# A change to a kernel

A Trainium2 kernel in Tile for eight cores. Each change is traced through the code before it is run; then its result is given, and at the end why.

## The reference

~~~python
import numpy as np
import jax
import jax.numpy as jnp
def _softmax(x, axis=-1):
    return jax.nn.softmax(x, axis=axis)
def _gelu(x):
    return jax.nn.gelu(x, approximate=True)
def _silu(x):
    return jax.nn.silu(x)
def _sigmoid(x):
    return jax.nn.sigmoid(x)
def _layernorm(x, axis=-1, eps=1e-05):
    m = jnp.mean(x, axis=axis, keepdims=True)
    v = jnp.var(x, axis=axis, keepdims=True)
    return (x - m) / jnp.sqrt(v + eps)
def _scatter_add(tgt, idx, src, axis=0):
    return tgt.at[idx].add(src)
def _segment_sum(src, seg, n):
    return jax.ops.segment_sum(src, seg, n)
kernel_name = 'mk_xattn_ffn_d1_seqx_r4_c7e211'
def setup_float32(seed: int=0):
    np.random.seed(seed)
    _w = jnp.asarray
    def _rec_inputs():
        import jax
        import jax.numpy as jnp
        _rk = jax.random.key(0)
        x = -0.0005207 + 1.001 * jax.random.normal(jax.random.fold_in(_rk, 1), (4, 512, 1024), jnp.float32)
        _lenS = 512 - jax.random.randint(jax.random.fold_in(_rk, 7), (4,), 0, max(1, 512 // 4) + 1, jnp.int32)
        _lenS2 = 64 - jax.random.randint(jax.random.fold_in(_rk, 8), (4,), 0, max(1, 64 // 4) + 1, jnp.int32)
        _ctx_4096P = jax.random.normal(jax.random.fold_in(_rk, 11), (4, 16, 1024), jnp.float32)
        _ctx_4096c = jax.random.dirichlet(jax.random.fold_in(_rk, 511), 0.3 * jnp.ones((16,), jnp.float32), (4, 64))
        _ctx_4096t = jnp.einsum('bsk,bkd->bsd', _ctx_4096c, _ctx_4096P)
        _ctx_4096t = _ctx_4096t * jax.lax.rsqrt(jnp.mean(jnp.square(_ctx_4096t)) + 1e-12) * 0.953939
        ctx_4096 = -0.00010331 + 0.999899 * (_ctx_4096t + 0.3 * jax.random.normal(jax.random.fold_in(_rk, 611), (4, 64, 1024), jnp.float32))
        return (x, ctx_4096)
    x, ctx_4096 = _rec_inputs()
    def _L0_xattn_setup():
        import jax, jax.numpy as jnp
        import numpy as np
        B, Q, D = (8, 64, 1024)
        CTX = 1024
        H, KV, HD = (16, 4, 96)
        G = H // KV
        key = jax.random.key(0)
        ks = jax.random.split(key, 6)
        s = 0.02
        return {'latents': jax.random.normal(ks[0], (B, Q, D), jnp.float32), 'context': jax.random.normal(ks[1], (B, CTX, D), jnp.float32), 'Wq': jax.random.normal(ks[2], (H * HD, D), jnp.float32) * s, 'Wk': jax.random.normal(ks[3], (KV * HD, D), jnp.float32) * s, 'Wv': jax.random.normal(ks[4], (KV * HD, D), jnp.float32) * s, 'Wo': jax.random.normal(ks[5], (D, H * HD), jnp.float32) * s}
    _L0_xattn_all = _L0_xattn_setup()
    _L0_xattn_in = {k: v for k, v in _L0_xattn_all.items() if k in ('Wq', 'Wk', 'Wv', 'Wo')}
    del _L0_xattn_all
    def _L0_ffn_setup():
        import jax, jax.numpy as jnp
        import numpy as np
        HIDDEN = 1024
        INTER = 2752
        B, S = (2, 512)
        QMAX = 127.0
        def fake_quant(t, axis):
            s = jnp.max(jnp.abs(t), axis=axis, keepdims=True) / QMAX
            s = jnp.maximum(s, 1e-08)
            q = jnp.clip(jnp.round(t / s), -QMAX - 1.0, QMAX) * s
            return t + jax.lax.stop_gradient(q - t)
        def qlinear(x, w):
            xq = fake_quant(x, axis=-1)
            wq = fake_quant(w, axis=1)
            return jnp.einsum('bsh,oh->bso', xq, wq)
        key = jax.random.key(0)
        k0, k1, k2, k3 = jax.random.split(key, 4)
        x = jax.random.normal(k0, (B, S, HIDDEN), dtype=jnp.float32)
        sc_h = 1.0 / np.sqrt(HIDDEN)
        sc_i = 1.0 / np.sqrt(INTER)
        w_gate = jax.random.normal(k1, (INTER, HIDDEN), dtype=jnp.float32) * sc_h
        w_up = jax.random.normal(k2, (INTER, HIDDEN), dtype=jnp.float32) * sc_h
        w_down = jax.random.normal(k3, (HIDDEN, INTER), dtype=jnp.float32) * sc_i
        return {'x': x, 'w_gate': w_gate, 'w_up': w_up, 'w_down': w_down}
    _L0_ffn_all = _L0_ffn_setup()
    _L0_ffn_in = {k: v for k, v in _L0_ffn_all.items() if k in ('w_gate', 'w_up', 'w_down')}
    del _L0_ffn_all
    return {'x': x, 'ctx_4096': ctx_4096, 'L0_xattn_Wq': _L0_xattn_in['Wq'], 'L0_xattn_Wk': _L0_xattn_in['Wk'], 'L0_xattn_Wv': _L0_xattn_in['Wv'], 'L0_xattn_Wo': _L0_xattn_in['Wo'], 'L0_ffn_w_gate': _L0_ffn_in['w_gate'], 'L0_ffn_w_up': _L0_ffn_in['w_up'], 'L0_ffn_w_down': _L0_ffn_in['w_down']}
def reference_float32(x, ctx_4096, L0_xattn_Wq, L0_xattn_Wk, L0_xattn_Wv, L0_xattn_Wo, L0_ffn_w_gate, L0_ffn_w_up, L0_ffn_w_down):
    import jax
    import jax.numpy as jnp
    def _L0_xattn_ref(latents, context, Wq, Wk, Wv, Wo):
        import jax, jax.numpy as jnp
        import numpy as np
        B, Q, D = (8, 64, 1024)
        CTX = 1024
        H, KV, HD = (16, 4, 96)
        G = H // KV
        b, q_len, _ = latents.shape
        hidden = jnp.concatenate([context, latents], axis=1)
        s_len = hidden.shape[1]
        q = (latents @ Wq.T).reshape(b, q_len, H, HD)
        k = (hidden @ Wk.T).reshape(b, s_len, KV, HD)
        v = (hidden @ Wv.T).reshape(b, s_len, KV, HD)
        q = q.transpose(0, 2, 1, 3).reshape(b, KV, G, q_len, HD)
        k = k.transpose(0, 2, 1, 3)
        v = v.transpose(0, 2, 1, 3)
        scale = 1.0 / jnp.sqrt(jnp.asarray(HD, q.dtype))
        scores = jnp.einsum('bkgqd,bksd->bkgqs', q, k) * scale
        attn = jax.nn.softmax(scores.astype(jnp.float32), axis=-1).astype(q.dtype)
        out = jnp.einsum('bkgqs,bksd->bkgqd', attn, v)
        out = out.reshape(b, H, q_len, HD).transpose(0, 2, 1, 3).reshape(b, q_len, H * HD)
        return out @ Wo.T
    def _L0_ffn_ref(x, w_gate, w_up, w_down):
        import jax, jax.numpy as jnp
        import numpy as np
        HIDDEN = 1024
        INTER = 2752
        B, S = (2, 512)
        QMAX = 127.0
        def fake_quant(t, axis):
            s = jnp.max(jnp.abs(t), axis=axis, keepdims=True) / QMAX
            s = jnp.maximum(s, 1e-08)
            q = jnp.clip(jnp.round(t / s), -QMAX - 1.0, QMAX) * s
            return t + jax.lax.stop_gradient(q - t)
        def qlinear(x, w):
            xq = fake_quant(x, axis=-1)
            wq = fake_quant(w, axis=1)
            return jnp.einsum('bsh,oh->bso', xq, wq)
        gate = qlinear(x, w_gate)
        up = qlinear(x, w_up)
        h = jax.nn.silu(gate) * up
        return qlinear(h, w_down)
    x = x + _L0_xattn_ref(_layernorm(x, axis=-1), ctx_4096, L0_xattn_Wq, L0_xattn_Wk, L0_xattn_Wv, L0_xattn_Wo)
    x = x + _L0_ffn_ref(_layernorm(x, axis=-1), L0_ffn_w_gate, L0_ffn_w_up, L0_ffn_w_down)
    return x
_drawn_inputs = setup_float32
def setup_float32(seed=0):
    import zlib
    import numpy as np
    out = dict(_drawn_inputs(seed))
    spreads = {}
    factors = {}
    for name, (base, spread) in spreads.items():
        noise = np.random.default_rng([zlib.crc32(name.encode()), seed]).standard_normal(out[name].shape)
        drawn = base * np.exp(spread * noise) if base else spread * noise
        out[name] = jnp.asarray(drawn.astype(out[name].dtype))
    for name, factor in factors.items():
        out[name] = (out[name] * factor).astype(out[name].dtype)
    return out
def setup_inputs():
    return {k: jnp.asarray(v).astype(jnp.bfloat16) for k, v in setup_float32(0).items()}
def reference(**inputs):
    out = reference_float32(**{k: v.astype(jnp.float32) for k, v in inputs.items()})
    return jax.tree.map(lambda v: v.astype(jnp.bfloat16), out)
~~~

## The kernel

This version passes the check below.

~~~python
from contextlib import ExitStack
from concourse import mybir, bass
from concourse.masks import make_identity
from concourse.libnrt import PhysicalAddress, get_dma_mask_from_physical, logical_to_physical_core_id
BF = mybir.dt.bfloat16
F32 = mybir.dt.float32
I8 = mybir.dt.int8
ALU = mybir.AluOpType
AF = mybir.ActivationFunctionType
X = mybir.AxisListType.X
POOL = mybir.EngineType.Pool
SCALE = 96.0 ** -0.5
GROUPS = [list(range(8))]
def input_shard_spec():
    eight = ("core_a", "core_b", "hbm")
    return {
        "x": (("core_a", "core_b"), None, None),
        "ctx_4096": (("core_a", "core_b"), None, None),
        "L0_xattn_Wq": ("hbm", None),
        "L0_xattn_Wk": ("hbm", None),
        "L0_xattn_Wv": ("hbm", None),
        "L0_xattn_Wo": (eight, None),
        "L0_ffn_w_gate": (eight, None),
        "L0_ffn_w_up": (eight, None),
        "L0_ffn_w_down": (eight, None),
    }
def kernel(tc, ins, outs):
    nc = tc.nc
    out = outs[0]
    x, ctx = ins["x"], ins["ctx_4096"]
    Wq, Wk, Wv, Wo = (ins["L0_xattn_" + n] for n in ("Wq", "Wk", "Wv", "Wo"))
    Wg, Wu, Wd = (ins["L0_ffn_w_" + n] for n in ("gate", "up", "down"))
    V, S, G, T = nc.vector, nc.scalar, nc.gpsimd, nc.tensor
    es = ExitStack()
    P0 = es.enter_context(tc.sbuf_pool(name="p0", bufs=1))
    idt = P0.tile([128, 128], BF, name="idt")
    make_identity(nc, idt[:])
    half = P0.tile([128, 1], F32, name="half")
    G.memset(half[:], -0.5)
    gu_all = [P0.tile([128, 8, 8, 344], BF, name="gu_all%d" % i) for i in range(2)]
    x1 = [P0.tile([128, 1024], F32, name="x1_%d" % c) for c in range(2)]
    xqT = [P0.tile([128, 8, 128], BF, name="xqT%d" % c) for c in range(2)]
    sx = [P0.tile([128, 1], F32, name="sx%d" % c) for c in range(2)]
    wsend = [P0.tile([128, 2752], BF, name="ws%d" % i) for i in range(2)]
    dsend = P0.tile([128, 22, 128], BF, name="dsend")
    def ln_stats(pool, src):
        st = pool.tile([128, 12], F32, name="bnst", bufs=3)
        mv = pool.tile([128, 4], F32, name="bnmv", bufs=4)
        V.bn_stats(st[:, 0:6], src[:, 0:512])
        V.bn_stats(st[:, 6:12], src[:, 512:1024])
        V.bn_aggr(mv[:, 0:2], st[:])
        V.tensor_scalar(mv[:, 2:3], mv[:, 1:2], 1e-5, None, ALU.add)
        G.tensor_tensor(mv[:, 3:4], mv[:, 2:3], half[:], ALU.pow)
        return mv
    def ln_norm(mv, src, dst):
        V.tensor_scalar(dst, src, mv[:, 0:1], mv[:, 3:4], ALU.subtract, ALU.mult)
    def absmax_scale(pool, am, s):
        n = s.shape[0]
        inv = pool.tile([128, 1], F32, name="inv", bufs=4)
        V.tensor_scalar(s, am, 1.0 / 127.0, 1e-8, ALU.mult, ALU.max)
        V.reciprocal(inv[0:n, :], s)
        return inv[0:n, :]
    def copy(eng, dst, src):
        if eng == "s":
            S.copy(dst, src)
        else:
            V.tensor_copy(dst, src)
    ae = ExitStack()
    A = ae.enter_context(tc.sbuf_pool(name="att", bufs=1))
    wo_all = A.tile([128, 8, 12, 128], BF, name="wo_all")
    aorecv = [A.tile([128, 1536], BF, name="aorecv%d" % c) for c in range(2)]
    wosend = A.tile([128, 12, 128], BF, name="wosend")
    qT = A.tile([128, 8, 512], BF, name="qT")
    kT = A.tile([128, 2, 576], BF, name="kT")
    v = A.tile([128, 4, 2, 98], BF, name="v")
    vc = A.tile([128, 2, 2, 98], BF, name="vc")
    kTc = A.tile([128, 2, 2, 128], BF, name="kTc")
    ones = A.tile([128, 128], BF, name="ones")
    aq = A.tile([128, 8], F32, name="aq")
    ak = A.tile([128, 2], F32, name="ak")
    xo = A.tile([128, 2, 1024], BF, name="xo")
    ee = ExitStack()
    e2 = ExitStack()
    E2 = e2.enter_context(tc.sbuf_pool(name="early2", bufs=1, side="right"))
    L1 = e2.enter_context(tc.sbuf_pool(name="loop", bufs=1, side="right"))
    E = ee.enter_context(tc.sbuf_pool(name="early", bufs=1, side="right"))
    aos = L1.tile([128, 3072], BF, name="aos")
    aosend = [aos[:, q * 768:(q + 1) * 768] for q in range(4)]
    atb = [L1.tile([128, 1024], BF, name="at%d" % i) for i in range(3)]
    nmz = [L1.tile([128, 4, 97], BF, name="nmz%d" % i) for i in range(2)]
    pe1 = ExitStack()
    PE1 = pe1.enter_context(tc.psum_pool(name="ps1", bufs=1))
    pid = nc.sync.partition_id()
    G.memset(vc[:], 0.0)
    G.memset(vc[0:64, 0, :, 96:97], 1.0)
    G.memset(vc[64:128, 1, :, 96:97], 1.0)
    G.memset(v[:, :, :, 96:97], 1.0)
    G.memset(dsend[:, 21, :], 0.0)
    V.memset(qT[96:97], 0.0)
    scratch = gu_all[1][:].rearrange("p r k o -> p (r k o)")
    def slot(i):
        return scratch[:, i * 1024:(i + 1) * 1024]
    def load(a, *parts):
        for (r0, n, w, src) in parts:
            nc.sync.dma_start(out=a[r0:r0 + n, 0:w], in_=src)
        return a
    def bank():
        return PE1.tile([128, 512], F32, name="bk", bufs=8)
    def transpose_blocks(mk, src, rows, dst, ncol=8, evict="s"):
        t = mk()[:].bitcast(BF).rearrange("p (k r) -> p k r", k=8)
        for k in range(ncol):
            T.transpose(t[:, k, 0:rows], src[0:rows, k * 128:(k + 1) * 128], idt[0:rows, 0:rows])
        copy(evict, dst, t[:, 0:ncol, 0:rows])
    xnT = E.tile([128, 8, 640], BF, name="xnT")
    wkT = aos[:, 0:1536].rearrange("p (k r) -> p k r", k=8)
    wvT = aos[:, 1536:3072].rearrange("p (k r) -> p k r", k=8)
    xt, wkv, wq = {}, {}, {}
    def load_x(t):
        xt[t] = load(slot(t), (0, 128, 1024, x[0, t * 128:(t + 1) * 128, :]))
    def load_kv(i, g):
        wkv[2 * i + g] = load(slot(5 + 2 * i + g), (0, 96, 1024, (Wk, Wv)[i][g * 96:(g + 1) * 96, :]))
    def load_q(i):
        g, j = i // 3, i % 3
        r0 = (4 * g + 3) * 96 + 32 * j
        wq[i] = load(slot(9 + i), (0, 96, 1024, Wq[(4 * g + j) * 96:(4 * g + j + 1) * 96, :]), (96, 32, 1024, Wq[r0:r0 + 32, :]))
    gu_nat = [[scratch[:, 16896 + t * 1024:17920 + t * 1024] for t in range(3)],
              [scratch[:, 19968:20992]] + [t[:] for t in atb[1:]]]
    dn_nat = E2.tile([128, 2752], BF, name="dn")
    wo_nat = scratch[:, 15360:16896]
    def load_gu(wi, t):
        load(gu_nat[wi][t], (0, 128 if t < 2 else 88, 1024, (Wg, Wu)[wi][t * 128:min(344, t * 128 + 128), :]))
    load_x(0)
    load_kv(0, 0)
    load_x(1)
    load_kv(0, 1)
    load_x(2)
    load_q(0)
    load_x(3)
    cx = load(slot(4), (0, 64, 1024, ctx[0]), (64, 64, 1024, ctx[0]))
    load_gu(0, 0)
    load_q(1)
    load_gu(0, 1)
    load_kv(1, 0)
    load_gu(0, 2)
    load_kv(1, 1)
    load(wo_nat, (0, 128, 1536, Wo[:, :]))
    load_q(2)
    load_gu(1, 0)
    load_q(3)
    load_gu(1, 1)
    load_gu(1, 2)
    load_q(4)
    load_q(5)
    load(dn_nat, (0, 128, 2752, Wd[:, :]))
    for c in range(2):
        nc.sync.dma_start(out=xo[:, c, :], in_=x[0, bass.ds((pid % 2) * 128 + c * 256, 128), :])
    def x_trans(t):
        transpose_blocks(bank, xt[t], 128, xnT[:, :, t * 128:(t + 1) * 128], evict="sssv"[t])
    def prep_kv(i, wT, ev):
        for g in range(2):
            transpose_blocks(bank, wkv[2 * i + g], 96, wT[:, :, g * 96:(g + 1) * 96], evict=ev)
    wqT = {}
    wq_store = [xqT[0][:], xqT[1][:], x1[0][:].bitcast(BF)[:, 0:1024].rearrange("p (k r) -> p k r", k=8),
                x1[1][:].bitcast(BF)[:, 0:1024].rearrange("p (k r) -> p k r", k=8)]
    def wq_trans(i):
        wqT[i] = wq_store[i % 4]
        transpose_blocks(bank, wq[i], 128, wqT[i], evict="s")
    qps = {}
    def q_proj(i, mk=None, ks=(0, 8)):
        g, j = i // 3, i % 3
        if ks[0] == 0:
            qps[i] = (mk or bank)()
        ps = qps[i]
        for k in range(*ks):
            T.matmul(ps[:], lhsT=wqT[i][:, k, :], rhs=xnT[:, k, 0:512], start=k == 0, stop=k == 7)
        if ks[1] < 8:
            return
        S.activation(qT[0:96, 4 * g + j, :], ps[0:96, :], AF.Copy, scale=SCALE)
        V.tensor_scalar(qT[32 * j:32 * j + 32, 4 * g + 3, :], ps[96:128, :], SCALE, None, ALU.mult)
        for hd in ((4 * g + j,) if j < 2 else (4 * g + 2, 4 * g + 3)):
            absmax(aq[0:96, hd:hd + 1], qT[0:96, hd, :])
    def absmax(dst, src):
        V.tensor_reduce(out=dst, in_=src, axis=X, op=ALU.max, apply_absolute_value=True)
    psc = []
    def k_proj(g):
        if g == 0:
            psc.append(bank())
        ps = bank()
        lt = [wkT[:, k, g * 96:g * 96 + 96] for k in range(8)]
        for k in range(8):
            T.matmul(ps[0:96, :], lhsT=lt[k], rhs=xnT[:, k, 0:512], start=k == 0, stop=k == 7)
        for k in range(8):
            T.matmul(psc[0][0:96, g * 64:g * 64 + 64], lhsT=lt[k], rhs=xnT[:, k, 512:576], start=k == 0, stop=k == 7)
        V.tensor_copy(kT[0:96, g, 0:512], ps[0:96, :])
        if g == 1:
            kc = psc[0][0:96, 0:128].rearrange("p (g n) -> p g n", g=2)
            V.tensor_copy(kT[0:96, :, 512:576], kc)
            for e in range(2):
                S.copy(kTc[0:96, :, e, 64 * e:64 * e + 64], kc)
            for h in range(2):
                absmax(ak[0:96, h:h + 1], kT[0:96, h, :])
    def v_proj(t):
        ps = bank()
        for k in range(8):
            T.matmul(ps[:, 0:192], lhsT=xnT[:, k, t * 128:(t + 1) * 128], rhs=wvT[:, k, :], start=k == 0, stop=k == 7)
        pv = ps[:, 0:192].rearrange("p (g d) -> p g d", g=2)
        if t < 4:
            S.copy(v[:, t, :, 0:96], pv)
        else:
            S.copy(vc[0:64, 0, :, 0:96], pv[0:64])
            S.copy(vc[64:128, 1, :, 0:96], pv[64:128])
    def scales(a, rows, widths):
        am = E.tile([128, 4], F32, name="wam", bufs=4)
        for i, (t, w) in enumerate(zip(a, widths)):
            V.tensor_reduce(out=am[0:rows, i:i + 1], in_=t[0:rows, 0:w], axis=X, op=ALU.max, apply_absolute_value=True)
        if len(a) > 1:
            V.tensor_reduce(out=am[0:rows, 3:4], in_=am[0:rows, 0:len(a)], axis=X, op=ALU.max)
        m = am[0:rows, 3:4] if len(a) > 1 else am[0:rows, 0:1]
        s = am[0:rows, 3:4]
        return s, absmax_scale(E, m, s)
    def requant(a, rows, n, s, inv, eng, qeng=None):
        i8 = E2.tile([128, 1024], I8, name="wi8", bufs=2)
        if qeng is None:
            S.activation(i8[0:rows, 0:n], a[0:rows, 0:n], AF.Copy, scale=inv)
        else:
            qeng.tensor_scalar(i8[0:rows, 0:n], a[0:rows, 0:n], inv, None, ALU.mult)
        dq = E2.tile([128, 1024], BF, name="wdq", bufs=4)
        eng.tensor_scalar(dq[0:rows, 0:n], i8[0:rows, 0:n], s, None, ALU.mult)
        return dq
    dqs = {}
    def quant_gu(wi, t):
        rows = 128 if t < 2 else 88
        a = gu_nat[wi][t]
        s, inv = scales([a], rows, [1024])
        dqs[wi, t] = requant(a, rows, 1024, s, inv, V)
    def trans_gu(wi, t, mk=None, ev=None):
        rows = 128 if t < 2 else 88
        snd = wsend[wi][:].rearrange("p (k r) -> p k r", k=8)
        transpose_blocks(mk or bank, dqs[wi, t], rows, snd[:, :, t * 128:t * 128 + rows], evict=ev or "svv"[t])
    def trans_wo():
        transpose_blocks(bank, wo_nat[:, 0:1024], 128, wosend[:, 0:8, :], evict="v")
        transpose_blocks(bank, wo_nat[:, 1024:1536], 128, wosend[:, 8:12, :], ncol=4)
    dn = [dn_nat[:, c0:c0 + w] for (c0, w) in ((0, 1024), (1024, 1024), (2048, 704))]
    dns = []
    dnam = []
    def max_dn(i):
        if i == 0:
            dnam.append(L1.tile([128, 4], F32, name="wam"))
        absmax(dnam[0][:, i:i + 1], dn[i])
        if i == 2:
            s = dnam[0][:, 3:4]
            V.tensor_reduce(out=s, in_=dnam[0][:, 0:3], axis=X, op=ALU.max)
            dns.extend((s, absmax_scale(L1, s, s)))
    def quant_dn(i):
        w = dn[i].shape[1]
        dqs["d", i] = requant(dn[i], 128, w, dns[0], dns[1], V, V)
    def trans_dn(i, mk, eng="s"):
        dq = dqs["d", i]
        t = mk[:, 0:512].bitcast(BF).rearrange("p (k r) -> p k r", k=8)
        nb = dn[i].shape[1] // 128
        for k in range(nb):
            T.transpose(t[:, k, :], dq[:, k * 128:(k + 1) * 128], idt[:])
        if i == 2:
            T.transpose(t[0:64, nb, :], dq[:, 640:704], idt[:])
        copy(eng, dsend[:, 8 * i:8 * i + nb, :], t[:, 0:nb, :])
        if i == 2:
            S.copy(dsend[0:64, 21, :], t[0:64, nb, :])
    def bound(g, ps):
        pr = L1.tile([128, 4], BF, name="pr", bufs=2)
        m = L1.tile([128, 1], F32, name="bound", bufs=2)
        flag = L1.tile([128, 1], mybir.dt.int32, name="flag", bufs=2)
        V.tensor_scalar(pr[0:96, :], aq[0:96, 4 * g:4 * g + 4], ak[0:96, g:g + 1], None, ALU.mult)
        T.matmul(ps[:, 0:4], lhsT=ones[0:96, :], rhs=pr[0:96, :], start=True, stop=True)
        V.tensor_reduce(out=m[:], in_=ps[:, 0:4], axis=X, op=ALU.max)
        V.tensor_scalar(flag[:], m[:], 64.0, None, ALU.is_le)
        return flag
    PE_, DVE_, ACT_ = mybir.EngineType.PE, mybir.EngineType.DVE, mybir.EngineType.Activation
    with tc.manual_schedule(engines={PE_, DVE_, POOL}):
        mv = [None] * 4
        mv[0] = ln_stats(E, xt[0])
        mv[1] = ln_stats(E, xt[1])
        prep_kv(0, wkT, "s")
        ln_norm(mv[0], xt[0], xt[0])
        x_trans(0)
        wq_trans(0)
        mv[2] = ln_stats(E, xt[2])
        ln_norm(mv[1], xt[1], xt[1])
        x_trans(1)
        mv[3] = ln_stats(E, xt[3])
        ln_norm(mv[2], xt[2], xt[2])
        transpose_blocks(bank, cx, 128, xnT[:, :, 512:640], evict="v")
        x_trans(2)
        ln_norm(mv[3], xt[3], xt[3])
        x_trans(3)
    region = tc.manual_schedule(engines={PE_, POOL})
    region.__enter__()
    G.memset(ones[:], 1.0)
    G.memset(kTc[0:96], 0.0)
    G.memset(kTc[96:97], 0.0)
    for e in range(2):
        G.memset(kTc[96:97, :, e, 64 * e:64 * e + 64], 1.0)
        G.memset(nmz[e][:], 0.0)
    G.memset(kT[96:97], 1.0)
    quant_gu(0, 0)
    wq_trans(1)
    quant_gu(0, 1)
    k_proj(0)
    quant_gu(0, 2)
    prep_kv(1, wvT, "s")
    trans_gu(0, 0)
    k_proj(1)
    trans_gu(0, 1)
    trans_gu(0, 2)
    with tc.collective(replica_groups=GROUPS, shared_outs=[gu_all[0][:]], sems=1, stream="gate") as c1:
        inc = c1.remote_dma_broadcast_einops(
            gu_all[0][:].rearrange("p r k o -> p r (k o)"), wsend[0][:], remote_sem=c1.sems[0], repeat="R p f -> S p R f")
        c1.wait_inc(c1.sems[0], inc, acquire=[gu_all[0][:]])
    wq_trans(2)
    q_proj(0)
    quant_gu(1, 0)
    wq_trans(3)
    v_proj(0)
    v_proj(1)
    q_proj(1)
    quant_gu(1, 1)
    wq_trans(4)
    v_proj(2)
    v_proj(3)
    quant_gu(1, 2)
    q_proj(2)
    wq_trans(5)
    trans_wo()
    v_proj(4)
    q_proj(3, None, (0, 4))
    flag0 = bound(0, bank())
    q_proj(3, None, (4, 8))
    trans_gu(1, 0)
    cc_cm = tc.collective(
        replica_groups=GROUPS,
        shared_outs=[wo_all[:], gu_all[1][:], aorecv[0][:], aorecv[1][:]], sems=5)
    cc = cc_cm.__enter__()
    i_wo = cc.remote_dma_broadcast_einops(
        wo_all[:].rearrange("p r k o -> p r (k o)"), wosend[:].rearrange("p k o -> p (k o)"),
        remote_sem=cc.sems[0], repeat="R p f -> S p R f")
    cc.wait_inc(cc.sems[0], i_wo, acquire=[wo_all[:]])
    def bcast_up(hf):
        ks = slice(4 * hf, 4 * hf + 4)
        inc = cc.remote_dma_broadcast_einops(
            gu_all[1][:, :, ks, :].rearrange("p r k o -> p r (k o)"), wsend[1][:, 1376 * hf:1376 * hf + 1376],
            remote_sem=cc.sems[1 + hf], repeat="R p f -> S p R f")
        cc.wait_inc(cc.sems[1 + hf], inc, acquire=[gu_all[1][:, :, ks, :]])
    pe1.close()
    pse = ExitStack()
    PS = pse.enter_context(tc.psum_pool(name="ps2", bufs=1, reuse_waits="tile"))
    mps = [PS.tile([128, 512], F32, name="mp%d" % i) for i in range(2)]
    pvo = [mps[0], PS.tile([128, 512], F32, name="pv")]
    cps = PS.tile([128, 512], F32, name="cps")
    sT = [PS.tile([128, 1024], F32, name="sT%d" % i) for i in range(2)]
    heads = [(c, g, j) for c in range(2) for g in range(2) for j in range(4)]
    at, atc = {}, {}
    def guard(g, flag):
        bounded = nc.values_load(flag[0:1, 0:1], engines=[PE_, DVE_])
        ps = mps[1]
        with tc.If(bounded == 0, preferred_fallthrough_block=False):
            for hd in range(4 * g, 4 * g + 4):
                nm = nmz[hd % 2]
                for q in range(4):
                    lt = qT[0:96, hd, q * 128:(q + 1) * 128]
                    part = L1.tile([128, 2], F32, name="part", bufs=2)
                    for i, ks in enumerate((slice(0, 512), slice(512, 576))):
                        w = ks.stop - ks.start
                        T.matmul(ps[:, 0:w], lhsT=lt, rhs=kT[0:96, g, ks], start=True, stop=True)
                        V.tensor_reduce(out=part[:, i:i + 1], in_=ps[:, 0:w], axis=X, op=ALU.max)
                    V.tensor_reduce(out=nm[:, q, 96:97], in_=part[:], axis=X, op=ALU.max, negate=True)
                for q in range(4):
                    T.matmul(ps[0:97, q * 128:(q + 1) * 128], lhsT=nm[:, q, :], rhs=idt[:], start=True, stop=True)
                V.tensor_copy(qT[96:97, hd, :], ps[96:97, :])
    def scores(t):
        c, g, j = heads[t]
        for b in range(4):
            T.matmul(sT[t % 2][:, b * 256:(b + 1) * 256], lhsT=kT[0:97, g, b * 128:(b + 1) * 128],
                     rhs=qT[0:97, 4 * g + j, c * 256:(c + 1) * 256], start=True, stop=True)
    def exps(t):
        at[t] = atb[t % 3][:].rearrange("p (b n) -> p b n", b=4)
        S.activation(atb[t % 3][:], sT[t % 2][:], AF.Exp)
    def scores_ctx(u):
        c, g, _ = heads[4 * u]
        for j in range(4):
            T.matmul(cps[:, (j // 2) * 256:(j // 2) * 256 + 256], lhsT=kTc[0:97, g, j % 2, :],
                     rhs=qT[0:97, 4 * g + j, c * 256:(c + 1) * 256], start=j % 2 == 0, stop=j % 2 == 1)
    def exps_ctx(u):
        atc[u] = E2.tile([128, 2, 256], BF, name="atc", bufs=2)
        S.activation(atc[u][:].rearrange("p b n -> p (b n)"), cps[:], AF.Exp)
    def pvs(t):
        c, g, j = heads[t]
        for q in range(2):
            o, qs = pvo[q][:, 98 * j:98 * j + 97], slice(q * 128, (q + 1) * 128)
            for b in range(4):
                T.matmul(o, lhsT=at[t][:, b, qs], rhs=v[:, b, g, 0:97], start=b == 0, stop=False)
            T.matmul(o, lhsT=atc[t // 4][:, j // 2, qs], rhs=vc[:, j % 2, g, 0:97], start=False, stop=True)
    def norm(u):
        c, g, _ = heads[4 * u]
        for q in range(2):
            po = pvo[q][:, 0:392].rearrange("p (h d) -> p h d", h=4)
            rc = L1.tile([128, 4, 1], F32, name="rc", bufs=2)
            V.reciprocal(rc[:], po[:, :, 96:97])
            V.tensor_tensor(aosend[2 * c + q][:, g * 384:g * 384 + 384].rearrange("p (h d) -> p h d", h=4), po[:, :, 0:96],
                            rc[:].to_broadcast([128, 4, 96]), ALU.mult)
    def exchange(c):
        for arm in tc.SwitchCoreId([POOL], n=256):
            r = arm.logical % 8
            h = r % 2
            for tgt, par in ((r ^ 1, 1 - h), (r, h)):
                phys = logical_to_physical_core_id(arm.logical - r + tgt, arm.node_id_4, trn_type="TRN2")
                pa = PhysicalAddress.from_phys(phys, node_id=arm.node_id_4)
                cc.remote_dma(aorecv[c][:, 768 * h:768 * h + 768], aosend[2 * c + par], remote_sem=cc.sems[3 + c],
                              pid=pa.pnc, routing_id=pa.rid,
                              dma_engine_mask=get_dma_mask_from_physical(arm.pa.phys, phys))
        cc.wait_inc(cc.sems[3 + c], 32, acquire=[aorecv[c][:]])
    aoT = {}
    def ao_trans(c, c0, nb, mk, eng):
        if c0 == 0:
            aoT[c] = L.tile([128, 12, 128], BF, name="aoT", bufs=2)
        transpose_blocks(lambda: mk[:, 0:512], aorecv[c][:, c0 * 128:(c0 + nb) * 128], 128, aoT[c][:, c0:c0 + nb, :], ncol=nb, evict=eng)
    def wo_half(c, hf, ps, ks=(0, 12)):
        hs = slice(hf * 512, (hf + 1) * 512)
        for kk in range(*ks):
            T.matmul(ps[:, 0:512], lhsT=aoT[c][:, kk, :], rhs=wo_all[:, 4 * hf:4 * hf + 4, kk, :],
                     start=kk == 0, stop=kk == 11)
        if ks[1] == 12 and c == 0:
            residual(c, hf, ps)
    st2 = {}
    def residual(c, hf, ps):
        hs = slice(hf * 512, (hf + 1) * 512)
        V.tensor_tensor(x1[c][:, hs], ps[:, 0:512], xo[:, c, hs], ALU.add)
    def stats(c, hf):
        hs = slice(hf * 512, (hf + 1) * 512)
        if hf == 0:
            st2[c] = L.tile([128, 12], F32, name="bnst", bufs=2)
        V.bn_stats(st2[c][:, hf * 6:hf * 6 + 6], x1[c][:, hs])
    xq = {}
    def ln2(c):
        xc = L.tile([128, 1024], F32, name="xc", bufs=1)
        mv = L.tile([128, 4], F32, name="bnmv", bufs=2)
        V.bn_aggr(mv[:, 0:2], st2[c][:])
        V.tensor_scalar(mv[:, 2:3], mv[:, 1:2], 1e-5, None, ALU.add)
        G.tensor_tensor(mv[:, 3:4], mv[:, 2:3], half[:], ALU.pow)
        ln_norm(mv, x1[c][:], xc[:])
        am = L.tile([128, 1], F32, name="xam", bufs=2)
        V.tensor_reduce(out=am[:], in_=xc[:], axis=X, op=ALU.max, apply_absolute_value=True)
        inv = absmax_scale(L, am[:], sx[c][:])
        i8 = E2.tile([128, 1024], I8, name="wi8", bufs=2)
        xq[c] = wsend[c][:, 0:1024]
        for hs in (slice(0, 512), slice(512, 1024)):
            S.activation(i8[:, hs], xc[:, hs], AF.Copy, scale=inv)
            V.tensor_copy(xq[c][:, hs], i8[:, hs])
    def xq_trans(c, mk):
        transpose_blocks(mk, xq[c], 128, xqT[c][:], evict="v")
    def xq_trans_halves(c, mks):
        for hf, mk in enumerate(mks):
            transpose_blocks(lambda: mk[:, 0:512], xq[c][:, hf * 512:(hf + 1) * 512], 128, xqT[c][:, 4 * hf:4 * hf + 4, :], ncol=4, evict="v")
    le = ExitStack()
    n = len(heads)
    with tc.manual_schedule(engines={DVE_, ACT_}):
        guard(0, flag0)
        scores(0)
        exps(0)
        scores_ctx(0)
        exps_ctx(0)
        scores(1)
        q_proj(4, lambda: mps[0])
        q_proj(5, lambda: pvo[1])
        trans_gu(1, 1, lambda: mps[1], "s")
        ee.close()
        L = le.enter_context(tc.sbuf_pool(name="late", bufs=1, side="right", reuse_waits="tile"))
        def wo_part(k0, k1):
            return lambda: wo_half(0, 0, mps[1], (k0, k1))
        fill = {2: lambda: max_dn(0), 4: lambda: max_dn(1), 5: lambda: max_dn(2), 6: lambda: quant_dn(0),
                8: lambda: quant_dn(1), 9: lambda: quant_dn(2),
                10: lambda: trans_dn(0, mps[1], "v"), 11: lambda: trans_dn(1, mps[1], "v"),
                12: lambda: ao_trans(0, 0, 8, mps[1], "v"), 13: lambda: ao_trans(0, 8, 4, mps[1], "v"),
                14: wo_part(0, 3), 15: wo_part(3, 6)}
        for t in range(n):
            u = t // 4
            if t + 1 < n:
                exps(t + 1)
            if t % 4 == 2 and u < 3:
                exps_ctx(u + 1)
            if t == 2:
                guard(1, flag1)
            if t + 2 < n:
                scores(t + 2)
            pvs(t)
            if t == 0:
                flag1 = bound(1, mps[1])
                trans_gu(1, 2, lambda: mps[1])
            if t % 4 == 1 and u < 3:
                scores_ctx(u + 1)
            if t % 4 == 3:
                norm(u)
            if t in fill:
                fill[t]()
            if t == 7:
                exchange(0)
                bcast_up(0)
        exchange(1)
        bcast_up(1)
        warm = L.tile([128, 1], F32, name="warm")
        S.activation(warm[:], half[:], AF.Silu)
        wo_half(0, 0, mps[1], (6, 12))
        stats(0, 0)
        wo_half(0, 1, sT[1])
        stats(0, 1)
        trans_dn(2, cps)
        ao_trans(1, 0, 4, mps[0], "v")
        ao_trans(1, 4, 4, mps[1], "s")
        wo_half(1, 0, cps, (0, 4))
        ao_trans(1, 8, 4, mps[0], "s")
        wo_half(1, 0, cps, (4, 12))
        wo_half(1, 1, pvo[1], (0, 8))
        ln2(0)
        xq_trans_halves(0, (mps[0], mps[1]))
        wo_half(1, 1, pvo[1], (8, 12))
        for hf, ps in enumerate((cps, pvo[1])):
            residual(1, hf, ps)
            stats(1, hf)
        ln2(1)
    region.__exit__(None, None, None)
    cc_cm.__exit__(None, None, None)
    le.close()
    e2.close()
    pse.close()
    ae.close()
    F = es.enter_context(tc.sbuf_pool(name="ffn", bufs=1, reuse_waits="tile"))
    PF = es.enter_context(tc.psum_pool(name="ps3", bufs=1, reuse_waits="tile"))
    down_all = F.tile([128, 8, 22, 128], BF, name="down_all")
    with tc.collective(replica_groups=GROUPS, shared_outs=[down_all[:]], sems=1) as c2:
        inc = c2.remote_dma_broadcast_einops(
            down_all[:].rearrange("p r k o -> p r (k o)"), dsend[:].rearrange("p k o -> p (k o)"),
            remote_sem=c2.sems[0], repeat="R p f -> S p R f")
        c2.wait_inc(c2.sems[0], inc, acquire=[down_all[:]])
    hq = {}
    def mm_tile():
        return PF.tile([128, 512], F32, name="mm", bufs=2)
    def gate_up(c, extra=None):
        h = F.tile([128, 2752], F32, name="h", bufs=2)
        hm = F.tile([128, 8], F32, name="hm", bufs=2)
        for R in range(8):
            if R == 6 and extra:
                extra()
            ps = PF.tile([128, 1024], F32, name="gu", bufs=3)
            for wi in range(2):
                for k in range(8):
                    T.matmul(ps[:, wi * 512:wi * 512 + 344], lhsT=xqT[c][:, k, :], rhs=gu_all[wi][:, R, k, :],
                             start=k == 0, stop=k == 7)
            sil = F.tile([128, 344], F32, name="sil", bufs=2)
            S.activation(sil[:], ps[:, 0:344], AF.Silu, scale=sx[c][:])
            hs = h[:, R * 344:(R + 1) * 344]
            V.scalar_tensor_tensor(hs, ps[:, 512:856], sx[c][:], sil[:], ALU.mult, ALU.mult)
            V.tensor_reduce(out=hm[:, R:R + 1], in_=hs, axis=X, op=ALU.max, apply_absolute_value=True)
        am = F.tile([128, 1], F32, name="ham", bufs=2)
        sh = F.tile([128, 1], F32, name="sh", bufs=2)
        V.tensor_reduce(out=am[:], in_=hm[:], axis=X, op=ALU.max)
        inv = absmax_scale(F, am[:], sh[:])
        q = F.tile([128, 2816], BF, name="hq", bufs=1)
        G.memset(q[:, 2752:2816], 0.0)
        for (c0, w) in ((0, 1024), (1024, 1024), (2048, 704)):
            i8 = F.tile([128, 1024], I8, name="hi8", bufs=2)
            S.activation(i8[:, 0:w], h[:, c0:c0 + w], AF.Copy, scale=inv)
            V.tensor_copy(q[:, c0:c0 + w], i8[:, 0:w])
        hq[c] = (q, sh)
    hqTs = {}
    def hq_trans(c):
        q = hq[c][0]
        hqT = hqTs[c] = F.tile([128, 22, 128], BF, name="hqT", bufs=2)
        for i, (c0, nb) in enumerate(((0, 8), (8, 8), (16, 6))):
            transpose_blocks(mm_tile, q[:, c0 * 128:(c0 + nb) * 128], 128, hqT[:, c0:c0 + nb, :], ncol=nb, evict="vsv"[i])
    def down(c, widths, done, extra=None):
        hqT, sh = hqTs[c], hq[c][1]
        y = F.tile([128, 1024], BF, name="y", bufs=2)
        c0 = 0
        for p, w in enumerate(widths):
            hs = slice(c0, c0 + w)
            ps = PF.tile([128, 512], F32, name="gu", bufs=3)
            for k in range(22):
                if extra and p == 1 and k == 14:
                    extra()
                T.matmul(ps[:, 0:w], lhsT=hqT[:, k, :], rhs=down_all[:, c0 // 128:(c0 + w) // 128, k, :],
                         start=k == 0, stop=k == 21)
            V.scalar_tensor_tensor(y[:, hs], ps[:, 0:w], sh[:], x1[c][:, hs], ALU.mult, ALU.add)
            done(y, hs)
            c0 += w
    with tc.manual_schedule(engines={mybir.EngineType.PE}):
        gate_up(0, lambda: xq_trans(1, mm_tile))
        gate_up(1, lambda: hq_trans(0))
    fin = gu_all[0][:].rearrange("p r k o -> p (r k o)")[:, 0:16384].rearrange("p (c r d) -> p c r d", c=2, r=8)
    with tc.collective(replica_groups=GROUPS, shared_outs=[fin], sems=7) as c3:
        def send(c, sem):
            def f(y, hs):
                sm = sem.pop(0)
                for arm in tc.SwitchCoreId([POOL], n=256):
                    r = arm.logical % 8
                    phys = logical_to_physical_core_id(arm.logical - r, arm.node_id_4, trn_type="TRN2")
                    pa = PhysicalAddress.from_phys(phys, node_id=arm.node_id_4)
                    full = get_dma_mask_from_physical(arm.pa.phys, phys)
                    bits = [e for e in range(16) if full >> e & 1][:8]
                    c3.remote_dma(fin[:, c, r, hs], y[:, hs], remote_sem=sm, pid=pa.pnc, routing_id=pa.rid,
                                  dma_engine_mask=sum(1 << e for e in bits))
                    if r == 0:
                        c3.wait_inc(sm, 64, acquire=[fin[:, c, :, hs]])
                for par in range(2):
                    dst = out.rearrange("b (t p) d -> p t b d", p=128)[:, 2 * c + par, :, hs]
                    eng = nc.scalar if par and c and hs.stop == 1024 else nc.sync
                    eng.dma_start(out=dst, in_=fin[:, c, par:8:2, hs])
            return f
        with tc.manual_schedule(engines={mybir.EngineType.PE}):
            down(0, (512, 512), send(0, list(c3.sems[0:2])), lambda: hq_trans(1))
            down(1, (256, 256, 256, 128, 128), send(1, list(c3.sems[2:7])))
    es.close()
~~~

## The check

Each version is built for the chip and then run in the instruction-level simulator with its race detector on. The run must end, and the outputs must be finite and agree with the reference within bounds. A version can fail by a data race, a semaphore race, a deadlock, NaN or inf, wrong values, a read of memory that it has not written, or a refusal by the build. The simulator fills memory that was never written with NaN and refuses most reads of bytes that still belong to an earlier tile. Tile gives a tile its slot at its first write; tiles of one tag take their slots in the order in which the code first writes them, while other ready work may be reordered; a deadlock over slots is found when the kernel is built.

## Change 1, to the kernel above

~~~diff
--- before.py
+++ after.py
@@ -166,15 +166,17 @@
         wqT[i] = wq_store[i % 4]
         transpose_blocks(bank, wq[i], 128, wqT[i], evict="s")
     qps = {}
-    def q_proj(i, mk=None, ks=(0, 8)):
+    def q_proj(i, mk=None, ks=(0, 8), evict=True):
         g, j = i // 3, i % 3
         if ks[0] == 0:
             qps[i] = (mk or bank)()
         ps = qps[i]
         for k in range(*ks):
             T.matmul(ps[:], lhsT=wqT[i][:, k, :], rhs=xnT[:, k, 0:512], start=k == 0, stop=k == 7)
-        if ks[1] < 8:
-            return
+        if ks[1] == 8 and evict:
+            q_evict(i)
+    def q_evict(i):
+        g, j, ps = i // 3, i % 3, qps[i]
         S.activation(qT[0:96, 4 * g + j, :], ps[0:96, :], AF.Copy, scale=SCALE)
         V.tensor_scalar(qT[32 * j:32 * j + 32, 4 * g + 3, :], ps[96:128, :], SCALE, None, ALU.mult)
         for hd in ((4 * g + j,) if j < 2 else (4 * g + 2, 4 * g + 3)):
@@ -272,9 +274,25 @@
         V.tensor_scalar(pr[0:96, :], aq[0:96, 4 * g:4 * g + 4], ak[0:96, g:g + 1], None, ALU.mult)
         T.matmul(ps[:, 0:4], lhsT=ones[0:96, :], rhs=pr[0:96, :], start=True, stop=True)
         V.tensor_reduce(out=m[:], in_=ps[:, 0:4], axis=X, op=ALU.max)
-        V.tensor_scalar(flag[:], m[:], 64.0, None, ALU.is_le)
+        V.tensor_scalar(flag[:], m[:], -1.0, None, ALU.is_le)
         return flag
     PE_, DVE_, ACT_ = mybir.EngineType.PE, mybir.EngineType.DVE, mybir.EngineType.Activation
+    def guard(g, flag, ps):
+        bounded = nc.values_load(flag[0:1, 0:1], engines=[PE_, DVE_])
+        with tc.If(bounded == 0, preferred_fallthrough_block=False):
+            for hd in range(4 * g, 4 * g + 4):
+                nm = nmz[hd % 2]
+                for q in range(4):
+                    lt = qT[0:96, hd, q * 128:(q + 1) * 128]
+                    part = L1.tile([128, 2], F32, name="part", bufs=2)
+                    for i, ks in enumerate((slice(0, 512), slice(512, 576))):
+                        w = ks.stop - ks.start
+                        T.matmul(ps[:, 0:w], lhsT=lt, rhs=kT[0:96, g, ks], start=True, stop=True)
+                        V.tensor_reduce(out=part[:, i:i + 1], in_=ps[:, 0:w], axis=X, op=ALU.max)
+                    V.tensor_reduce(out=nm[:, q, 96:97], in_=part[:], axis=X, op=ALU.max, negate=True)
+                for q in range(4):
+                    T.matmul(ps[0:97, q * 128:(q + 1) * 128], lhsT=nm[:, q, :], rhs=idt[:], start=True, stop=True)
+                V.tensor_copy(qT[96:97, hd, :], ps[96:97, :])
     with tc.manual_schedule(engines={PE_, DVE_, POOL}):
         mv = [None] * 4
         mv[0] = ln_stats(E, xt[0])
@@ -332,9 +350,13 @@
     trans_wo()
     v_proj(4)
     q_proj(3, None, (0, 4))
+    ordered = tc.manual_schedule(engines={DVE_, ACT_})
+    ordered.__enter__()
     flag0 = bound(0, bank())
-    q_proj(3, None, (4, 8))
+    q_proj(3, None, (4, 8), False)
     trans_gu(1, 0)
+    guard(0, flag0, bank())
+    q_evict(3)
     cc_cm = tc.collective(
         replica_groups=GROUPS,
         shared_outs=[wo_all[:], gu_all[1][:], aorecv[0][:], aorecv[1][:]], sems=5)
@@ -358,23 +380,6 @@
     sT = [PS.tile([128, 1024], F32, name="sT%d" % i) for i in range(2)]
     heads = [(c, g, j) for c in range(2) for g in range(2) for j in range(4)]
     at, atc = {}, {}
-    def guard(g, flag):
-        bounded = nc.values_load(flag[0:1, 0:1], engines=[PE_, DVE_])
-        ps = mps[1]
-        with tc.If(bounded == 0, preferred_fallthrough_block=False):
-            for hd in range(4 * g, 4 * g + 4):
-                nm = nmz[hd % 2]
-                for q in range(4):
-                    lt = qT[0:96, hd, q * 128:(q + 1) * 128]
-                    part = L1.tile([128, 2], F32, name="part", bufs=2)
-                    for i, ks in enumerate((slice(0, 512), slice(512, 576))):
-                        w = ks.stop - ks.start
-                        T.matmul(ps[:, 0:w], lhsT=lt, rhs=kT[0:96, g, ks], start=True, stop=True)
-                        V.tensor_reduce(out=part[:, i:i + 1], in_=ps[:, 0:w], axis=X, op=ALU.max)
-                    V.tensor_reduce(out=nm[:, q, 96:97], in_=part[:], axis=X, op=ALU.max, negate=True)
-                for q in range(4):
-                    T.matmul(ps[0:97, q * 128:(q + 1) * 128], lhsT=nm[:, q, :], rhs=idt[:], start=True, stop=True)
-                V.tensor_copy(qT[96:97, hd, :], ps[96:97, :])
     def scores(t):
         c, g, j = heads[t]
         for b in range(4):
@@ -461,70 +466,69 @@
             transpose_blocks(lambda: mk[:, 0:512], xq[c][:, hf * 512:(hf + 1) * 512], 128, xqT[c][:, 4 * hf:4 * hf + 4, :], ncol=4, evict="v")
     le = ExitStack()
     n = len(heads)
-    with tc.manual_schedule(engines={DVE_, ACT_}):
-        guard(0, flag0)
-        scores(0)
-        exps(0)
-        scores_ctx(0)
-        exps_ctx(0)
-        scores(1)
-        q_proj(4, lambda: mps[0])
-        q_proj(5, lambda: pvo[1])
-        trans_gu(1, 1, lambda: mps[1], "s")
-        ee.close()
-        L = le.enter_context(tc.sbuf_pool(name="late", bufs=1, side="right", reuse_waits="tile"))
-        def wo_part(k0, k1):
-            return lambda: wo_half(0, 0, mps[1], (k0, k1))
-        fill = {2: lambda: max_dn(0), 4: lambda: max_dn(1), 5: lambda: max_dn(2), 6: lambda: quant_dn(0),
-                8: lambda: quant_dn(1), 9: lambda: quant_dn(2),
-                10: lambda: trans_dn(0, mps[1], "v"), 11: lambda: trans_dn(1, mps[1], "v"),
-                12: lambda: ao_trans(0, 0, 8, mps[1], "v"), 13: lambda: ao_trans(0, 8, 4, mps[1], "v"),
-                14: wo_part(0, 3), 15: wo_part(3, 6)}
-        for t in range(n):
-            u = t // 4
-            if t + 1 < n:
-                exps(t + 1)
-            if t % 4 == 2 and u < 3:
-                exps_ctx(u + 1)
-            if t == 2:
-                guard(1, flag1)
-            if t + 2 < n:
-                scores(t + 2)
-            pvs(t)
-            if t == 0:
-                flag1 = bound(1, mps[1])
-                trans_gu(1, 2, lambda: mps[1])
-            if t % 4 == 1 and u < 3:
-                scores_ctx(u + 1)
-            if t % 4 == 3:
-                norm(u)
-            if t in fill:
-                fill[t]()
-            if t == 7:
-                exchange(0)
-                bcast_up(0)
-        exchange(1)
-        bcast_up(1)
-        warm = L.tile([128, 1], F32, name="warm")
-        S.activation(warm[:], half[:], AF.Silu)
-        wo_half(0, 0, mps[1], (6, 12))
-        stats(0, 0)
-        wo_half(0, 1, sT[1])
-        stats(0, 1)
-        trans_dn(2, cps)
-        ao_trans(1, 0, 4, mps[0], "v")
-        ao_trans(1, 4, 4, mps[1], "s")
-        wo_half(1, 0, cps, (0, 4))
-        ao_trans(1, 8, 4, mps[0], "s")
-        wo_half(1, 0, cps, (4, 12))
-        wo_half(1, 1, pvo[1], (0, 8))
-        ln2(0)
-        xq_trans_halves(0, (mps[0], mps[1]))
-        wo_half(1, 1, pvo[1], (8, 12))
-        for hf, ps in enumerate((cps, pvo[1])):
-            residual(1, hf, ps)
-            stats(1, hf)
-        ln2(1)
+    q_proj(4, lambda: mps[0])
+    q_proj(5, lambda: pvo[1])
+    scores(0)
+    exps(0)
+    scores_ctx(0)
+    exps_ctx(0)
+    scores(1)
+    trans_gu(1, 1, lambda: mps[1], "s")
+    ee.close()
+    L = le.enter_context(tc.sbuf_pool(name="late", bufs=1, side="right", reuse_waits="tile"))
+    def wo_part(k0, k1):
+        return lambda: wo_half(0, 0, mps[1], (k0, k1))
+    fill = {3: lambda: max_dn(0), 4: lambda: max_dn(1), 5: lambda: max_dn(2), 7: lambda: quant_dn(0),
+            8: lambda: quant_dn(1), 9: lambda: quant_dn(2),
+            10: lambda: trans_dn(0, mps[1], "v"), 11: lambda: trans_dn(1, mps[1], "v"),
+            12: lambda: ao_trans(0, 0, 8, mps[1], "v"), 13: lambda: ao_trans(0, 8, 4, mps[1], "v"),
+            14: wo_part(0, 3), 15: wo_part(3, 6)}
+    for t in range(n):
+        u = t // 4
+        if t + 1 < n:
+            exps(t + 1)
+        if t % 4 == 3 and u < 3:
+            exps_ctx(u + 1)
+        if t == 2:
+            guard(1, flag1, mps[1])
+        if t + 2 < n:
+            scores(t + 2)
+        pvs(t)
+        if t == 0:
+            trans_gu(1, 2, lambda: mps[1], "s")
+            bcast_up(0)
+            flag1 = bound(1, mps[1])
+        if t % 4 == 2 and u < 3:
+            scores_ctx(u + 1)
+        if t % 4 == 3:
+            norm(u)
+        if t in fill:
+            fill[t]()
+        if t == 7:
+            exchange(0)
+            bcast_up(1)
+    exchange(1)
+    warm = L.tile([128, 1], F32, name="warm")
+    S.activation(warm[:], half[:], AF.Silu)
+    wo_half(0, 0, mps[1], (6, 12))
+    stats(0, 0)
+    wo_half(0, 1, sT[1])
+    stats(0, 1)
+    trans_dn(2, cps)
+    ao_trans(1, 0, 4, mps[0], "v")
+    ao_trans(1, 4, 4, mps[1], "s")
+    wo_half(1, 0, cps, (0, 4))
+    ao_trans(1, 8, 4, mps[0], "s")
+    wo_half(1, 0, cps, (4, 12))
+    wo_half(1, 1, pvo[1], (0, 8))
+    ln2(0)
+    xq_trans_halves(0, (mps[0], mps[1]))
+    wo_half(1, 1, pvo[1], (8, 12))
+    for hf, ps in enumerate((cps, pvo[1])):
+        residual(1, hf, ps)
+        stats(1, hf)
+    ln2(1)
+    ordered.__exit__(None, None, None)
     region.__exit__(None, None, None)
     cc_cm.__exit__(None, None, None)
     le.close()
~~~

### Trace

1. Hunks in order.
 - `q_proj` gains `evict=True`, and its tail becomes `q_evict(i)`, touching `qT`, `aq` and `qps[i]`.
 - `bound` compares with -1.0 instead of 64.0.
 - `guard` moves up and takes `ps` as a parameter.
 - `ordered` (DVE, ACT) is entered before `bound(0, bank())`. Then come `q_proj(3, None, (4, 8), False)`, `trans_gu(1, 0)`, `guard(0, flag0, bank())` in tag `bk`, and `q_evict(3)`, all before `cc` opens.
 - In the attention part, `q_proj(4)` and `q_proj(5)` precede `scores(0)`. `scores_ctx` moves from t%4==1 to 2 and `exps_ctx` from 2 to 3. `max_dn(0)` moves from t=2 to 3 and `quant_dn(0)` from 6 to 7. `bcast_up(0)` moves to t=0 and `bcast_up(1)` to t=7. `bound(1)` now follows `trans_gu(1, 2)`, which evicts with "s".

2. The threshold. `m` is the maximum over four head columns of a sum of products of two absolute maxima, so m >= 0. `ALU.is_le` against -1.0 gives 0, and `tc.If(bounded == 0)` is taken on every core for both groups. The fallback body now runs, so its arithmetic has to be right and not merely buildable.

3. The body for g=0, hd=0, q=0. `lt` is qT[0:96, 0, 0:128]. The first matmul is 512 wide, one full bank, and the second is 64 wide. The reduces fill part[:, 0] and part[:, 1], and the negated maximum goes to nm[:, 0, 96:97]. After q=3, four matmuls with `lhsT=nm[:, q, :]` (128x97) against the identity write ps[0:97, 512 columns]. Columns 0..95 of `nm` are zero from `G.memset(nmz[e][:], 0.0)`, so nothing unwritten is read. Each start=True clears the bank's written bits but not its data, as the Trainium skill's PSUM page states, so the earlier 128-column pieces survive. Row 96 is copied to qT[96:97, hd, :], with start partition 96 on both sides. hd=2 reuses nmz[0] after hd=0's matmuls; both are tile accesses, so the write-after-read is tracked.

4. Does subtracting the maximum preserve the softmax? `scores` multiplies kT[96] = 1 by qT[96] = -max. The context part uses kTc[96, g, e], which is 1 only in its own 64 columns, so the pair of accumulating matmuls adds -max once to each half. Both parts use the same bf16 value, so its rounding cancels in the division by column 96. The exponentials stay near or below one, and the row maximum keeps the denominator away from zero.

5. Is everything guard(0) reads ready before `q_evict(3)`? It reads heads 0..3. Heads 0, 1 and 2 come from q_proj(0), (1) and (2), and head 3 gets rows 0:32, 32:64 and 64:96 from those same three calls. `q_evict(3)` has g=1, j=0 and writes qT[0:96, 4] and qT[0:32, 7], in neither case group 0. `kT` is complete after k_proj(1). `aq` columns 0..3 are complete after q_proj(2), because j=2 does heads 2 and 3. The delayed eviction leaves guard(0) no missing input.

6. Group 1. q_proj(4) does head 5. q_proj(5) does heads 6 and 7, after q_evict(3) and q_proj(4) wrote the other rows of head 7. `bound(1, mps[1])` at t=0 follows all of them. guard(1) at t=2 precedes scores(4), the first group 1 head. `scores_ctx(1)` is also group 1; in the new order it runs at t=2, after the guard and after pvs(2). At t=1, ahead of the guard, it would have taken row 96 as zero while scores(4) took -max. The new condition t%4==2 closes exactly that inconsistency. scores(2) and scores(3) are group 0 and already guarded.

7. The `cps` and `atc` rotation. Context scores 1 are written at t=2 and exponentiated at t=3, then read at pvs(4). At t=7, exps_ctx(2) takes atc[0]'s slot, last read at pvs(3). At t=11, exps_ctx(3) takes atc[1]'s slot, last read at pvs(7). `cps` is rewritten at t=6 after exps_ctx(1) at t=3, and at t=10 after the exponential at t=7. The last context exponential at t=11 precedes `trans_dn(2, cps)`. Two buffers suffice.

8. PSUM banks in the early part. After v_proj(4) the `bk` tiles are q_proj(3)'s, bound's, trans_gu(1,0)'s and guard's. Only q_proj(3)'s stays open across the guard, so 4 of 8 slots cover the span. Can PE block on guard's bank? Its previous holder is a `bk` tile other than q_proj(3)'s, and that holder's evictions precede in program order and need nothing later. Accumulation k=0..7 of q_proj(3) is finished before the guard, and bound's matmul uses another bank.

9. Later banks. q_proj(4) fills mps[0] and is evicted before pvs(0) starts there; q_proj(5) likewise in pvo[1]. mps[1] serves trans_gu(1,1), trans_gu(1,2), bound(1), guard(1), then trans_dn(0) at t=10. Each use has its reader issued before the next writer, and these are tile dependencies. PE, DVE and ACT all follow code order, in which each wait points backwards, so no cycle appears.

10. Broadcasts. `bcast_up(0)` at t=0 follows trans_gu(1,0), (1,1) and (1,2), so wsend[1][:, 0:1376] is written. Its destination overlays `scratch`. After `cc` opens, is scratch still read? q_proj(4) and (5) read xqT storage, `trans_gu` reads `wdq`, and dn_nat lives in E2; none reads scratch. `bcast_up(1)` at t=7 reads columns 1376..2751. ln2(1) overwrites columns 0..1023 much later, after a tracked send. Pool order is wo, up0, exchange(0), up1, exchange(1), identical on all cores, with semaphores 0, 1, 3, 2, 4 each used once. While Pool waits, other engines need nothing from it until ln2, so no circular wait forms. exchange(0) follows norm(1), which fills aosend[0] and [1].

11. Pools and `wdq`. xnT's last reader q_proj(5) precedes `ee.close()`. The `wdq` allocations are six gate/up tiles and then d0, d1, d2. d0 takes slot 2, held by (0,2); d1 takes (1,0)'s and d2 takes (1,1)'s, all transposed by t=0. max_dn at 3, 4, 5 precedes quant_dn at 7, 8, 9, and the transposes are at 10, 11 and the tail.

12. Weighing. The riskiest new access is the taken fallback's write of qT[96] against the context scores. `if t % 4 == 2 and u < 3: scores_ctx(u + 1)`, placed after guard(1), closes it. Residual risk lies in how the builder treats a rotating `bk` tile first written inside the If; `part`, with bufs=2, is likewise first written there, and the lines show no conflict. The forced guard costs time but keeps the mathematics, so the forecast is a pass.

Verdict before the run: it passes the check (chance of passing: 83 in 100).

### Result

The version passed the check.

## Why change 1 passed

A near version gave wrong values:

~~~text
AssertionError: relative error 4.381422e-02 > 2e-2
assert 0.04381422430987673 < 0.02
~~~

From that version to this one (the hunks that bear on the fault; 5 others are left out):

~~~diff
--- before.py
+++ after.py
@@ -462,68 +467,67 @@
     le = ExitStack()
     n = len(heads)
-    with tc.manual_schedule(engines={DVE_, ACT_}):
-        guard(0, flag0)
-        scores(0)
-        exps(0)
-        scores_ctx(0)
-        exps_ctx(0)
-        scores(1)
-        q_proj(4, lambda: mps[0])
-        q_proj(5, lambda: pvo[1])
-        trans_gu(1, 1, lambda: mps[1], "s")
-        ee.close()
-        L = le.enter_context(tc.sbuf_pool(name="late", bufs=1, side="right", reuse_waits="tile"))
-        def wo_part(k0, k1):
-            return lambda: wo_half(0, 0, mps[1], (k0, k1))
-        fill = {2: lambda: max_dn(0), 4: lambda: max_dn(1), 5: lambda: max_dn(2), 6: lambda: quant_dn(0),
-                8: lambda: quant_dn(1), 9: lambda: quant_dn(2),
-                10: lambda: trans_dn(0, mps[1], "v"), 11: lambda: trans_dn(1, mps[1], "v"),
-                12: lambda: ao_trans(0, 0, 8, mps[1], "v"), 13: lambda: ao_trans(0, 8, 4, mps[1], "v"),
-                14: wo_part(0, 3), 15: wo_part(3, 6)}
-        for t in range(n):
-            u = t // 4
-            if t + 1 < n:
-                exps(t + 1)
-            if t % 4 == 2 and u < 3:
-                exps_ctx(u + 1)
-            if t == 2:
-                guard(1, flag1)
-            if t + 2 < n:
-                scores(t + 2)
-            pvs(t)
-            if t == 0:
-                flag1 = bound(1, mps[1])
-                trans_gu(1, 2, lambda: mps[1])
-            if t % 4 == 1 and u < 3:
-                scores_ctx(u + 1)
-            if t % 4 == 3:
-                norm(u)
-            if t in fill:
-                fill[t]()
-            if t == 7:
-                exchange(0)
-                bcast_up(0)
-        exchange(1)
-        bcast_up(1)
-        warm = L.tile([128, 1], F32, name="warm")
-        S.activation(warm[:], half[:], AF.Silu)
-        wo_half(0, 0, mps[1], (6, 12))
-        stats(0, 0)
-        wo_half(0, 1, sT[1])
-        stats(0, 1)
-        trans_dn(2, cps)
-        ao_trans(1, 0, 4, mps[0], "v")
-        ao_trans(1, 4, 4, mps[1], "s")
-        wo_half(1, 0, cps, (0, 4))
-        ao_trans(1, 8, 4, mps[0], "s")
-        wo_half(1, 0, cps, (4, 12))
-        wo_half(1, 1, pvo[1], (0, 8))
-        ln2(0)
-        xq_trans_halves(0, (mps[0], mps[1]))
-        wo_half(1, 1, pvo[1], (8, 12))
-        for hf, ps in enumerate((cps, pvo[1])):
-            residual(1, hf, ps)
-            stats(1, hf)
-        ln2(1)
+    q_proj(4, lambda: mps[0])
+    q_proj(5, lambda: pvo[1])
+    scores(0)
+    exps(0)
+    scores_ctx(0)
+    exps_ctx(0)
+    scores(1)
+    trans_gu(1, 1, lambda: mps[1], "s")
+    ee.close()
+    L = le.enter_context(tc.sbuf_pool(name="late", bufs=1, side="right", reuse_waits="tile"))
+    def wo_part(k0, k1):
+        return lambda: wo_half(0, 0, mps[1], (k0, k1))
+    fill = {3: lambda: max_dn(0), 4: lambda: max_dn(1), 5: lambda: max_dn(2), 7: lambda: quant_dn(0),
+            8: lambda: quant_dn(1), 9: lambda: quant_dn(2),
+            10: lambda: trans_dn(0, mps[1], "v"), 11: lambda: trans_dn(1, mps[1], "v"),
+            12: lambda: ao_trans(0, 0, 8, mps[1], "v"), 13: lambda: ao_trans(0, 8, 4, mps[1], "v"),
+            14: wo_part(0, 3), 15: wo_part(3, 6)}
+    for t in range(n):
+        u = t // 4
+        if t + 1 < n:
+            exps(t + 1)
+        if t % 4 == 3 and u < 3:
+            exps_ctx(u + 1)
+        if t == 2:
+            guard(1, flag1, mps[1])
+        if t + 2 < n:
+            scores(t + 2)
+        pvs(t)
+        if t == 0:
+            trans_gu(1, 2, lambda: mps[1], "s")
+            bcast_up(0)
+            flag1 = bound(1, mps[1])
+        if t % 4 == 2 and u < 3:
+            scores_ctx(u + 1)
+        if t % 4 == 3:
+            norm(u)
+        if t in fill:
+            fill[t]()
+        if t == 7:
+            exchange(0)
+            bcast_up(1)
+    exchange(1)
+    warm = L.tile([128, 1], F32, name="warm")
+    S.activation(warm[:], half[:], AF.Silu)
+    wo_half(0, 0, mps[1], (6, 12))
+    stats(0, 0)
+    wo_half(0, 1, sT[1])
+    stats(0, 1)
+    trans_dn(2, cps)
+    ao_trans(1, 0, 4, mps[0], "v")
+    ao_trans(1, 4, 4, mps[1], "s")
+    wo_half(1, 0, cps, (0, 4))
+    ao_trans(1, 8, 4, mps[0], "s")
+    wo_half(1, 0, cps, (4, 12))
+    wo_half(1, 1, pvo[1], (0, 8))
+    ln2(0)
+    xq_trans_halves(0, (mps[0], mps[1]))
+    wo_half(1, 1, pvo[1], (8, 12))
+    for hf, ps in enumerate((cps, pvo[1])):
+        residual(1, hf, ps)
+        stats(1, hf)
+    ln2(1)
+    ordered.__exit__(None, None, None)
     region.__exit__(None, None, None)
     cc_cm.__exit__(None, None, None)
~~~

With `flag` comparing `ALU.is_le` against -1.0, `m` is never negative, so every guard takes its fallback and writes -max into `qT[96:97, hd, :]`. Local and context scores of one head must both use that row. The risky spot is `scores_ctx(1)`, the first context block of group 1. Here `if t % 4 == 2 and u < 3: scores_ctx(u + 1)` runs at t=2 after `guard(1, flag1, mps[1])`, and `exps_ctx(1)` follows at t=3.

The near version ran `scores_ctx(u + 1)` at t=1 and `exps_ctx(1)` at t=2, both before `guard(1, flag1)`. Its flag line is in none of the printed hunks that bear on the fault, so it is taken to compare with -1.0 as well; with the fallback not taken this order would give right values, as it does in the passing kernel. The context part therefore used row 96 as `V.memset(qT[96:97], 0.0)` left it, while `scores(4)` to `scores(7)` used -max. `pvs(4)` to `pvs(7)` then summed context terms exp(s) with local terms exp(s - max), so the normalisation did not cancel. That gives finite wrong values, as in "relative error 4.381422e-02". Only c=0, g=1 is hit: `scores_ctx(3)` came at t=9, after the guard.

The rule, one shift per softmax row, comes from the code. The same order stands in the passing kernel, where the bound `64.0` protects it as long as the fallback is not taken: row 96 is then zero for both parts.

The trace in hindsight. The forecast was right. Step 6 decided it: it named the t=1 order, "it would have taken row 96 as zero while scores(4) took -max", which is the near version's fault. The passing version does not have it. Step 7's rotation recounts correctly: context scores at t=2, 6 and 10, exponentials at t=3, 7 and 11. Step 11's four `wdq` slots recount too. One sentence of step 10 is false: "While Pool waits, other engines need nothing from it until ln2". `ao_trans(0, 0, 8, mps[1], "v")` at t=12 already reads `aorecv[0]`, which the sends of `exchange(0)` on Pool fill, and `cc.wait_inc` does not itself hold Pool: it makes later accesses of the acquired buffers wait for the count. The conclusion that no circular wait forms still stands, because what `exchange(0)` waits for lies earlier in code order, `aosend[0]` and `aosend[1]` included, which `norm(0)` and `norm(1)` have filled by t=7. The result settles step 12's doubt, a guess about the builder, over the `bk` and `part` tiles first written inside the If: they build and simulate. A run on a chip: not run.

To carry over. When a change makes a rarely taken branch run, list every reader of the value it writes and check that each partial result of one softmax row is issued after that branch, context part included.
